# A change to a kernel

A Trainium2 kernel in raw Bass. Each change is traced through the code before it is run; then its result is given, and at the end why.

## The inputs

The reference program's inputs, by name, type and shape:

~~~text
x: float32 [6250, 256]
src: int32 [100000]
dst: int32 [100000]
edge_type_64: int32 [100000]
L0_gnn_query_emb: float32 [256]
L0_gnn_Wq: float32 [256, 256]
L0_gnn_bq: float32 [256]
L0_gnn_Wk: float32 [256, 256]
L0_gnn_bk: float32 [256]
L0_gnn_Wv: float32 [256, 256]
L0_gnn_bv: float32 [256]
L0_gnn_rel_w: float32 [64, 64]
L0_gnn_Wo: float32 [256, 256]
L0_gnn_bo: float32 [256]
L0_gnn_gamma: float32 [256]
L0_gnn_beta: float32 [256]
L0_mix_Wqkv: float32 [1536, 256]
L0_mix_Wout: float32 [256, 512]
L0_mix_bout: float32 [256]
L0_ffn_W1: float32 [256, 1024]
L0_ffn_b1: float32 [1024]
L0_ffn_Wg: float32 [1024, 8]
L0_ffn_bg: float32 [8]
L0_ffn_Wd: float32 [8, 1024, 256]
L0_ffn_bd: float32 [8, 256]
~~~

## The kernel

This version passes the check below. Parts that the changes do not touch are left out, as marked.

~~~python
import itertools
from contextlib import ExitStack
import numpy as np
import concourse.bass as bass
from concourse import mybir
F32 = mybir.dt.float32
BF16 = mybir.dt.bfloat16
I32 = mybir.dt.int32
ALU = mybir.AluOpType
ACT = mybir.ActivationFunctionType
AX_X = mybir.AxisListType.X
P = 128
C = 256
KC = C // P
N = 6250
E = 100000
QUAD = 4
NBLK = 52
NPAD = NBLK * P
XBLK = NBLK + 2
RBLK = 49
PBLK = 50
H, D = 4, 64
NREL = 64
MH, MD = 8, 64
MI = MH * MD
HID = 1024
HC = HID // P
NEXP = 8
EPS = 1e-5
WCAT = 3 * C + 2 * MI
TS_ROWS = 104
TS_COLS = 8
# ... lines 34 to 37 left out
    def __init__(self, eng, sem, base=0):
        self.eng, self.sem, self.base, self.n = eng, sem, base, 0
# ... lines 40 to 44 left out
def rows(ap, k):
    return ap.rearrange("(k p) f -> p k f", k=k)
def stage_weights(nc, A, M, R):
    with ExitStack() as ctx:
        sb = lambda name, shape, dt=F32: ctx.enter_context(nc.sbuf_tensor(name, shape, dt))
        sem = lambda name: ctx.enter_context(nc.semaphore(name))
# ... lines 51 to 64 left out
        wcat, bias = M["wcat"], M["bias"]
# ... lines 66 to 149 left out
def stage_project(nc, A, M, R):
    with ExitStack() as ctx:
        sb = lambda name, shape, dt=F32: ctx.enter_context(nc.sbuf_tensor(name, shape, dt))
        ps = lambda name, shape: ctx.enter_context(nc.psum_tensor(name, shape, F32))
        sem = lambda name: ctx.enter_context(nc.semaphore(name))
# ... lines 155 to 158 left out
        mv = sb("pmv", [P, 2])
# ... lines 160 to 176 left out
        t_ps = ps("pt_ps", [P, KC, P])
# ... lines 178 to 189 left out
        S = {n: sem("p_" + n) for n in names.split()}
        wcat, bias, q3 = M["wcat"], M["bias"], M["q3"]
# ... lines 192 to 195 left out
        TURNS = PBLK // 2
# ... lines 197 to 352 left out
            def turn(w, n):
                pe.wait_ge(S["xn_ready"], n + 1)
                pe.wait_ge(S["xnt_ready"], n)
                for k in range(KC):
                    ins = nc.tensor.transpose(t_ps[:, k, :], xn[:, w, k * P:(k + 1) * P], M["ident"][:])
                ins.then_inc(S["turned"], 1)
# ... lines 359 to 366 left out
                ins = nc.tensor.transpose(t_ps[:, k, :], xn[:, 0, k * P:(k + 1) * P], M["ident"][:])
# ... lines 368 to 385 left out
        sb = lambda name, shape, dt=F32: ctx.enter_context(nc.sbuf_tensor(name, shape, dt))
        sem = lambda name: ctx.enter_context(nc.semaphore(name))
# ... lines 388 to 413 left out
        S = {n: sem("t_" + n) for n in names.split()}
# ... lines 415 to 503 left out
SLOTS = 16
HALF = SLOTS // 2
GROUPS = 4
GROUP = SLOTS // GROUPS
TURNS_E = T // SLOTS
def stage_scores(nc, A, M, R):
    with ExitStack() as ctx:
        sb = lambda name, shape, dt=F32: ctx.enter_context(nc.sbuf_tensor(name, shape, dt))
        sem = lambda name: ctx.enter_context(nc.semaphore(name))
        kv = sb("s_kv", [P, SLOTS, 2 * C])
        index = sb("s_index", [P, GROUPS, GROUP], I32)
        local = sb("s_local", [P, 2, HALF * P], BF16)
        kind = sb("s_kind", [P, 2, GROUP * P], BF16)
# ... lines 517 to 519 left out
        part = sb("s_part", [P, 2, HALF, H])
        q_ps = [ctx.enter_context(nc.psum_tensor(f"s_q_ps{b}", [P, GROUP, C], F32)) for b in range(2)]
        rel_ps = [ctx.enter_context(nc.psum_tensor(f"s_rel_ps{b}", [P, 2 * GROUP, D], F32)) for b in range(2)]
        gathered = [sem(f"s_gathered{g}") for g in range(GROUPS)]
# ... lines 524 to 526 left out
        S = {n: sem("s_" + n) for n in names.split()}
# ... lines 528 to 580 left out
        def _(pool):
            with pool.Fori(0, TURNS_E) as i:
                for g in range(GROUPS):
# ... lines 584 to 588 left out
                    for b in range(GROUP):
                        last = g == GROUPS - 1
                        nc.gpsimd.indirect_dma_start(out=kv[:, g * GROUP + b, 0:C if last else 2 * C], out_offset=None,
                                                     in_=R["kv"].rearrange("n (a c) -> (n a) c", a=2) if last else R["kv"],
                                                     in_offset=bass.IndirectOffsetOnAxis(ap=index[:, g, b:b + 1], axis=0)
# ... lines 594 to 631 left out
        def _(pe):
            at_block = [pe.alloc_register(f"s_at{u}") for u in range(SLOTS)]
            with pe.Fori(0, TURNS_E) as i:
                regs = load_row(pe, at_block, M["blk"][0:1, bass.ds(i * SLOTS, SLOTS)], RBLK - 1)
                for g in range(GROUPS):
# ... lines 637 to 641 left out
                    for u in range(GROUP):
# ... lines 643 to 647 left out
                        half = slice(b * NREL, (b + 1) * NREL)
# ... lines 649 to 652 left out
def stage_softmax(nc, A, M, R):
    with ExitStack() as ctx:
        sb = lambda name, shape, dt=F32: ctx.enter_context(nc.sbuf_tensor(name, shape, dt))
        sem = lambda name: ctx.enter_context(nc.semaphore(name))
# ... lines 657 to 672 left out
        bank = [ctx.enter_context(nc.psum_tensor(f"m_bank{b}", [P, 4, P], F32)) for b in range(4)]
# ... lines 674 to 681 left out
        S = {n: sem("m_" + n) for n in names.split()}
# ... lines 683 to 719 left out
                ins = nc.tensor.transpose(small[0:H, j, 0:TS_ROWS], ends[:, j, :], M["ident"][0:TS_ROWS, 0:TS_ROWS])
# ... lines 721 to 723 left out
                ins = nc.tensor.transpose(small[0:TS_ROWS, j, 0:H], carry[:, j, :], M["ident"][0:H, 0:H])
# ... lines 725 to 808 left out
AGG = C + H
def stage_aggregate(nc, A, M, R):
    with ExitStack() as ctx:
        sb = lambda name, shape, dt=F32: ctx.enter_context(nc.sbuf_tensor(name, shape, dt))
        sem = lambda name: ctx.enter_context(nc.semaphore(name))
# ... lines 814 to 817 left out
        index = sb("a_index", [P, GROUP], I32)
# ... lines 819 to 824 left out
        S = {n: sem("a_" + n) for n in names.split()}
        POOL_TILES = (range(0, GROUP), range(GROUP, HALF))
        ACT_TILES = (range(GROUP, HALF), range(0, GROUP))
        sums = M["sums"]
# ... lines 829 to 842 left out
        def _(act):
# ... lines 844 to 848 left out
            with act.Fori(0, TURNS_E) as i:
                for h in range(2):
# ... lines 851 to 854 left out
                    nc.scalar.copy(ex[:, h].rearrange("p u h -> p (u h)"),
                                   M["scores"][:, bass.ds(hh, 1), :].rearrange("p a c -> p (a c)")).then_inc(S["ex_ready"], 1)
# ... lines 857 to 869 left out
        def _(pool):
            nc.gpsimd.memset(sums[:], 0.0).then_inc(S["zeroed"], 1)
            pool.wait_ge(S["started"], 1)
            def gather(turn):
                pool.wait_ge(S["index_ready"], turn + 1)
                pool.nop(nofuse=True)
                for b in range(GROUP):
                    nc.gpsimd.indirect_dma_start(out=v[:, 1, GROUP + b, :], out_offset=None,
                                                 in_=R["kv"].rearrange("n (a c) -> (n a) c", a=2),
                                                 in_offset=bass.IndirectOffsetOnAxis(ap=index[:, b:b + 1], axis=0)
                                                 ).then_inc(tail_in, 16)
# ... lines 881 to 902 left out
        def _(dve):
# ... lines 904 to 915 left out
            def add(h, i, regs):
                for u in range(HALF):
# ... lines 918 to 922 left out
                    at = (sums, odd)[u % 2][:, bass.ds(regs[h * HALF + u], 1), :].rearrange("p a c -> p (a c)")
                    nc.vector.tensor_tensor(at, at, sum_ps[u][:], ALU.add).then_inc(S["added"], 1)
# ... lines 925 to 929 left out
            with dve.Fori(0, TURNS_E - 1) as i:
                prepare(1, i * 2 + 1)
                regs = row(i)
# ... lines 933 to 936 left out
            regs = row(i)
# ... lines 938 to 957 left out
def load_row(eng, regs, row, most):
    eng.load(regs, row)
# ... lines 960 to 965 stand in the diff
        ps = lambda name, shape: ctx.enter_context(nc.psum_tensor(name, shape, F32))
        sem = lambda name: ctx.enter_context(nc.semaphore(name))
        wo = sb("n_wo", [P, KC, C])
        bo = sb("n_bo", [P, C])
# ... lines 970 to 977 stand in the diff
        xnt = sb("n_xnt", [P, 2, QUAD, KC * P])
# ... lines 979 to 986 stand in the diff
        rstd = sb("n_rstd", [P, 2, QUAD])
        wg = sb("h_wg", [P, HC, LANES])
        bg = sb("h_bg", [P, NEXP])
        fold = sb("h_fold", [P, NEXP])
        ht = sb("h_ht", [P, HC, QUAD * P])
        lt = sb("h_lt", [P, QUAD * P])
        swap_ps = [ps(f"n_swap_ps{b}", [P, 2, KC * P]) for b in range(2)]
        y_ps = ps("n_y_ps", [P, QUAD, C])
        h_ps = [ps(f"h_h_ps{b}", [P, QUAD * P]) for b in range(2)]
        l_ps = ps("h_l_ps", [P, QUAD * P])
        z_ps = ps("h_z_ps", [P, QUAD, NEXP])
        fixed_in = sem("n_fixed_in")
# ... lines 999 to 1028 stand in the diff
                sp.dma_start(xn[:, w, 0:n], quad(R["xn"], q)).then_inc(rest_in[w], 16)
                sp.dma_start(x[:, w, 0:n], quad(A["x"], q)).then_inc(rest_in[w], 16)
            load_v(0)
            sp.dma_start(wo[:], rows(A["L0_gnn_Wo"], KC)).then_inc(fixed_in, 16)
# ... lines 1033 to 1040 stand in the diff
            sp.wait_ge(S["padded"], 1)
# ... lines 1042 to 1057 stand in the diff
            nc.gpsimd.tensor_tensor(beta[:], beta[:], bout[:], ALU.add).then_inc(S["bias_ready"], 1)
            pool.wait_ge(S["bias_ready"], 1)
# ... lines 1060 to 1080 left out
            for s in range(NQ + 1):
                if s < NQ:
                    prepare_rest(s)
                if s + 1 < NQ:
                    prepare_v(s + 1)
                if s >= 1:
# ... lines 1087 to 1098 stand in the diff
                    act.wait_ge(S["h_done"], q * HC + c + 1)
                    if q >= 1 and c == 0:
# ... lines 1101 to 1107 stand in the diff
                act.wait_ge(S[f"mv{j}_ready"], q * QUAD + n)
# ... lines 1109 to 1122 stand in the diff
                    deviation(s - 2, 1)
# ... lines 1124 to 1136 stand in the diff
            graph = Steps(dve, S["g_steps"])
            second = Steps(dve, S["s_steps"])
# ... lines 1139 to 1142 left out
            nc.vector.tensor_reduce(fold[:], M["ident"][:].rearrange("p (j e) -> p e j", e=LANES)[:, 0:NEXP, :], AX_X,
                                    ALU.add).then_inc(S["folded"], 1)
            nc.vector.memset(M["logits"][:, RBLK:, :], 0.0).then_inc(S["rest_set"], 1)
# ... lines 1146 to 1150 left out
            def statistics(st, src, j, n):
                for b in range(n):
                    st.mark(nc.vector.bn_stats(stats[:, j, b, :], src[:, b, :]))
                st.settle()
                for b in range(n):
                    nc.vector.bn_aggr(mv[:, j, b, :], stats[:, j, b, :]).then_inc(S[f"mv{j}_ready"], 1)
# ... lines 1157 to 1160 left out
            def messages(q):
                w, n = q % 2, full(q)
                at = sums[:, q * QUAD:q * QUAD + n, 0:C]
                part = at.rearrange("p b (h d) -> p b h d", d=D)
# ... lines 1165 to 1168 left out
                nc.vector.tensor_tensor(v[:, w, 0:n], v[:, w, 0:n], at, ALU.add).then_inc(S["msg_ready"], 1)
            def graph_moments(q):
                w, n = q % 2, full(q)
                dve.wait_ge(S["y_done"], q + 1)
                dve.wait_ge(S["xn_ready"], q + 1)
                nc.vector.tensor_tensor(y[:, w, 0:n], y_ps[:, 0:n], xn[:, w, 0:n], ALU.add).then_inc(S["y_sum"], 1)
                dve.wait_ge(S["y_sum"], q + 1)
                statistics(graph, y[:, w], 0, n)
            def graph_norm(q):
                w, n = q % 2, full(q)
                inverse(graph, 0, q, n)
                for b in range(n):
                    ins = nc.vector.tensor_scalar(y[:, w, b, :], y[:, w, b, :], mv[:, 0, b, 0:1], rstd[:, 0, b:b + 1],
                                                  ALU.subtract, ALU.mult)
                ins.then_inc(S["y_normed"], 1)
# ... lines 1184 to 1201 stand in the diff
                n = full(q) * P
                dve.wait_ge(S["high_done"], q + 1)
                nc.vector.tensor_copy(lt[:, 0:n], l_ps[:, 0:n]).then_inc(S["l_copied"], 1)
            def read_logits(q):
                n = full(q)
                dve.wait_ge(S["l_done"], q + 1)
                nc.vector.tensor_tensor(M["logits"][:, q * QUAD:q * QUAD + n, :], z_ps[:, 0:n, :],
                                        bg[:, None, :].broadcast_to([P, n, NEXP]), ALU.add).then_inc(S["z_read"], 1)
# ... lines 1210 to 1224 left out
            dve.wait_ge(S["z_read"], NQ)
            dve.wait_ge(S["rest_set"], 1)
        @block.tensor
        def _(pe):
            pe.wait_ge(fixed_in, 80)
            def swap_bank(n):
# ... lines 1231 to 1239 stand in the diff
                                                      src[:, b, k * P:(k + 1) * P], M["ident"][:])
# ... lines 1241 to 1249 stand in the diff
                    for k in range(KC):
                        ins = nc.tensor.matmul(y_ps[:, b, :], turned[:, b, k * P:(k + 1) * P], wo[:, k, :],
                                               start=(k == 0), stop=(k == KC - 1))
                ins.then_inc(S["y_done"], 1)
# ... lines 1254 to 1260 stand in the diff
                                                   M["z"][:, k, :], start=(k == 0), stop=(k == KC - 1))
# ... lines 1262 to 1278 stand in the diff
                    pe.wait_ge(S["l_copied"], q)
                n = full(q) * P
                for j in range(HALF_C):
                    c = half * HALF_C + j
                    ins = nc.tensor.matmul(l_ps[j * LANES:(j + 1) * LANES, 0:n], wg[:, c, :], ht[:, c, 0:n],
                                           start=(half == 0), stop=(half == 1), skip_group_check=True)
                ins.then_inc(S[done], 1)
# ... lines 1286 to 1292 left out
            pe.wait_ge(S["gate_in"], 64)
            pe.wait_ge(S["folded"], 1)
            for s in range(NQ + 4):
                run = 0 <= s - 3 < NQ
                if s < NQ:
                    turn_messages(s)
# ... lines 1299 to 1320 stand in the diff
        sb = lambda name, shape, dt=F32: ctx.enter_context(nc.sbuf_tensor(name, shape, dt))
        sem = lambda name: ctx.enter_context(nc.semaphore(name))
        largest = sb("r_largest", [P, NBLK])
        prob = sb("r_prob", [P, NBLK, NEXP])
# ... lines 1325 to 1331 left out
        before = sb("r_before", [P, NEXP, NBLK])
# ... lines 1333 to 1349 left out
        expert = sb("r_expert", [P, NTILE])
# ... lines 1351 to 1355 left out
        CHUNK = 7
        chunks = range(0, RBLK, CHUNK)
        S = {n: sem("r_" + n) for n in names.split()}
        block = ctx.enter_context(nc.Block())
        @block.sync
        def _(sp):
            for e in range(NEXP):
                sp.dma_start(M["wd"][:, e], rows(A["L0_ffn_Wd"][e], HC)).then_inc(S["experts_in"], 16)
            sp.dma_start(M["bd"][:].rearrange("p e n -> p (e n)"), A["L0_ffn_bd"].rearrange("(a e) n -> a (e n)", a=1)
                         .broadcast_to([P, NEXP * C])).then_inc(S["experts_in"], 16)
            sp.wait_ge(S["experts_in"], 16 * (1 + NEXP))
# ... lines 1367 to 1388 left out
        def _(dve):
# ... lines 1390 to 1394 left out
            then(nc.vector.tensor_reduce(largest[:], M["logits"][:], AX_X, ALU.max))
            nc.vector.tensor_tensor(prob[:], M["logits"][:], by_node(largest), ALU.subtract).then_inc(S["shifted"], 1)
# ... lines 1397 to 1439 left out
            for lo in chunks:
                part = slice(lo, lo + CHUNK)
# ... lines 1442 to 1447 left out
            dve.wait_ge(S["tiles_hot"], len(chunks))
# ... lines 1449 to 1452 left out
            nc.vector.tensor_scalar(M["expert"][:], expert[0:1, :], -1.0, None, ALU.add).then_inc(S["expert_ready"], 1)
            st.mark(nc.vector.memset(M["near"][:], 0))
            dve.wait_ge(S["placed"], 1)
            st.mark(nc.vector.tensor_copy(M["weight"][:], perm_ps[:, 1, :]))
# ... lines 1457 to 1460 left out
            st.mark(nc.vector.tensor_copy(M["token"][:], id_f[:]))
            then(nc.vector.tensor_scalar(M["near"][:, 0:NTILE // QUAD, :].rearrange("p t b -> p (t b)"), id_f[:],
                                         float(N - 1), None, ALU.min))
            dve.wait_ge(S["expert_ready"], 1)
        @block.tensor
        def _(pe):
# ... lines 1467 to 1471 left out
            for c, lo in enumerate(chunks):
                pe.wait_ge(S["lanes_hot"], c + 1)
                pe.wait_ge(S["weighted"], c + 1)
                for b in range(lo, lo + CHUNK):
                    ins = nc.tensor.matmul(perm_ps[:].rearrange("p k t -> p (k t)"), lane_hot[:, b, :],
                                           placed_value[:, b].rearrange("p k t -> p (k t)"),
                                           start=(b == 0), stop=(b == RBLK - 1))
            ins.then_inc(S["placed"], 1)
def stage_experts(nc, A, M, R, out):
    with ExitStack() as ctx:
# ... lines 1482 to 1502 stand in the diff
                for s in (*gathered, *scattered, *S.values()):
                    pool.sem_clear(s)
# ... lines 1505 to 1627 stand in the diff
             "lane64": sb("lane64", [P, 1]), "col": sb("col", [P, P]),
             "bound": sb("bound", [P, NBLK]), "count": sb("count", [EROWS, NBLK]),
# ... lines 1630 to 1636 stand in the diff
            M["src"] = sbe("src", [P, TS_ROWS + 2, TS_COLS])
            M["local"] = sbe("local", [P, TS_ROWS, TS_COLS])
            M["segment"] = sbe("segment", [TS_ROWS, TS_COLS * P])
            M["scores"] = sbe("scores", [P, TS_ROWS, TS_COLS * H])
            with ExitStack() as queries:
                M["q3"] = queries.enter_context(nc.sbuf_tensor("q3", [P, NBLK, 3, C], BF16))
                with ExitStack() as project:
# ... lines 1644 to 1646 left out
                    stage_weights(nc, A, M, R)
                    stage_project(nc, A, M, R)
                stage_tiles(nc, A, M, R)
# ... lines 1650 to 1656 stand in the diff
                dbg(nc, M, R)
# ... lines 1658 to 1668 left out
def kernel(**inputs):
# ... lines 1670 to 1675 left out
    src, kind = arrays.pop("src"), arrays.pop("edge_type_64")
# ... lines 1677 to 1684 left out
    ins = {name: nc.dram_tensor(f"in_{name}", a.shape, mybir.dt.from_np(a.dtype), kind="ExternalInput").ap()
           for name, a in arrays.items()}
# ... lines 1687 to 1690 left out
~~~

## The check

Each version is built for the chip and then run in the instruction-level simulator with its race detector on. The run must end, and the outputs must be finite and agree with the reference within bounds. A version can fail by a data race, a semaphore race, a deadlock, NaN or inf, wrong values, a read of memory that it has not written, or a refusal by the build. The simulator fills memory that was never written with NaN and refuses most reads of bytes that still belong to an earlier tile.

## Change 1, to the kernel above

~~~diff
--- before.py
+++ after.py
@@ -960,6 +960,7 @@
     return [eng.snap(r, min_val=0, max_val=most) for r in regs]
 NQ = NBLK // QUAD
 LANES = 32
+HALF_C = HC // 2
 def stage_nodes(nc, A, M, R):
     with ExitStack() as ctx:
         sb = lambda name, shape, dt=F32: ctx.enter_context(nc.sbuf_tensor(name, shape, dt))
@@ -970,8 +971,8 @@
         gamma = sb("n_gamma", [P, C])
         beta = sb("n_beta", [P, C])
         bout = sb("n_bout", [P, C])
-        rden = sb("n_rden", [P, NBLK, H])
-        none = sb("n_none", [P, NBLK])
+        rden = sb("n_rden", [P, RBLK, H])
+        none = sb("n_none", [P, RBLK])
         v = sb("n_v", [P, 2, QUAD, C])
         x = sb("n_x", [P, 2, QUAD, C])
         xn = sb("n_xn", [P, 2, QUAD, C])
@@ -979,8 +980,12 @@
         y = sb("n_y", [P, 2, QUAD, C])
         z = sb("n_z", [P, 2, QUAD, C])
         turned = sb("n_turned", [P, QUAD, KC * P])
-        out = sb("n_out", [P, 2, QUAD, 2 * C])
+        x1 = sb("n_x1", [P, 2, QUAD, C])
+        x2 = sb("n_x2", [P, QUAD, C])
         x2t = sb("n_x2t", [P, 2, QUAD, KC * P])
+        hid = sb("h_hid", [P, 2, QUAD, HALF_C * P])
+        w1 = sb("h_w1", [P, KC, HID])
+        b1 = sb("h_b1", [P, HC])
         stats = sb("n_stats", [P, 2, QUAD, 6])
         mv = sb("n_mv", [P, 2, QUAD, 2])
         std = sb("n_std", [P, 2, QUAD])
@@ -999,30 +1004,37 @@
         v_in = [sem(f"n_v_in{w}") for w in range(2)]
         rest_in = [sem(f"n_rest_in{w}") for w in range(2)]
         stored = [sem(f"n_stored{w}") for w in range(2)]
+        hid_out = [sem(f"h_hid_out{w}") for w in range(2)]
         names = ("den_steps bias_ready v_ready xn_ready x_ready scaled msg_ready y_done y_sum y_normed y_scaled "
                  "x1_ready x2_ready mv0_ready mv1_ready std0_ready std1_ready g_steps s_steps swap_done swap_copied h_done gelu_done low_done "
                  "high_done l_copied l_done z_read padded gate_in folded rest_set")
         S = {n: sem("n_" + n) for n in names.split()}
         sums = M["sums"]
-        HALF_C = HC // 2
         full = lambda q: min(QUAD, RBLK - q * QUAD)
         halves = lambda q: [range(lo, min(lo + 2, full(q))) for lo in range(0, full(q), 2)]
-        swaps = list(itertools.accumulate([0] + [len(halves(s - d)) for s in range(NQ + 2) for d in range(3)
-                                                 if 0 <= s - d < NQ]))
-        kinds = [(s - d, d) for s in range(NQ + 2) for d in range(3) if 0 <= s - d < NQ]
-        swap_no = lambda q, d: swaps[kinds.index((q, d))]
+        uses = []
+        for step in range(NQ + 4):
+            here = lambda lag: 0 <= step - lag < NQ
+            uses += [("messages", step, m) for m in range(len(halves(step)))] if here(0) else []
+            uses += [("tokens", step - 4, c) for c in range(6, HC)] if here(4) else []
+            uses += [("mixer", step - 1, m) for m in range(len(halves(step - 1)))] if here(1) else []
+            uses += [("tokens", step - 3, c) for c in range(HALF_C)] if here(3) else []
+            uses += [("x2", step - 2, m) for m in range(len(halves(step - 2)))] if here(2) else []
+            uses += [("tokens", step - 3, c) for c in range(HALF_C, 6)] if here(3) else []
+        use_no = {use: n for n, use in enumerate(uses)}
+        after = lambda kind, q: use_no[kind, q, (HC if kind == "tokens" else len(halves(q))) - 1] + 1
         block = ctx.enter_context(nc.Block())
         quad = lambda ap, q: ap[q * QUAD * P:(q * QUAD + full(q)) * P, :].rearrange("(b p) c -> p b c", p=P)
         @block.sync
         def _(sp):
             def load_v(q):
                 if q >= 2:
-                    sp.wait_ge(S["swap_done"], swap_no(q - 2, 0) + len(halves(q - 2)))
+                    sp.wait_ge(S["swap_done"], after("messages", q - 2))
                 sp.dma_start(v[:, q % 2, 0:full(q)], quad(R["kv"][:, C:], q)).then_inc(v_in[q % 2], 16)
             def load_rest(q):
                 w, n = q % 2, full(q)
                 if q >= 2:
-                    sp.wait_ge(S["swap_done"], swap_no(q - 2, 1) + len(halves(q - 2)))
+                    sp.wait_ge(S["swap_done"], after("mixer", q - 2))
                     sp.wait_ge(S["y_scaled"], 2 * (q - 1))
                 sp.dma_start(xnt[:, w, 0:n], R["xnt"][q * QUAD:q * QUAD + n].rearrange("b p n -> p b n")
                              ).then_inc(rest_in[w], 16)
@@ -1033,8 +1045,8 @@
             for tile, name in ((bo, "L0_gnn_bo"), (gamma, "L0_gnn_gamma"), (beta, "L0_gnn_beta"), (bout, "L0_mix_bout")):
                 sp.dma_start(tile[:], A[name].rearrange("(a n) -> a n", a=1).broadcast_to([P, C])).then_inc(fixed_in, 16)
             load_rest(0)
-            sp.dma_start(M["w1"][:], rows(A["L0_ffn_W1"], KC)).then_inc(S["gate_in"], 16)
-            sp.dma_start(M["b1"][:], A["L0_ffn_b1"].rearrange("(c p) -> p c", p=P),
+            sp.dma_start(w1[:], rows(A["L0_ffn_W1"], KC)).then_inc(S["gate_in"], 16)
+            sp.dma_start(b1[:], A["L0_ffn_b1"].rearrange("(c p) -> p c", p=P),
                          allow_slow_non_contiguous=True).then_inc(S["gate_in"], 16)
             sp.dma_start(bg[:], A["L0_ffn_bg"].rearrange("(a n) -> a n", a=1).broadcast_to([P, NEXP])
                          ).then_inc(S["gate_in"], 16)
@@ -1042,16 +1054,25 @@
             sp.dma_start(wg[:, :, 0:NEXP], rows(A["L0_ffn_Wg"], HC)).then_inc(S["gate_in"], 16)
             load_v(1)
             load_rest(1)
-            for s in range(1, NQ + 2):
+            def store_hidden(q, half):
+                sp.wait_ge(S["swap_copied"], use_no["tokens", q, half * HALF_C + HALF_C - 1] + 1)
+                lo = C + half * HALF_C * P
+                sp.dma_start(quad(R["xh"][:, lo:lo + HALF_C * P], q), hid[:, half, 0:full(q)]).then_inc(hid_out[half], 16)
+            for s in range(1, NQ + 4):
                 if s + 1 < NQ:
                     load_v(s + 1)
                     load_rest(s + 1)
-                if s >= 2:
+                if s >= 4:
+                    store_hidden(s - 4, 1)
+                if 0 <= s - 2 < NQ:
                     q = s - 2
-                    sp.wait_ge(S["x2_ready"], q + 1)
-                    sp.dma_start(quad(R["x12"], q), out[:, q % 2, 0:full(q)]).then_inc(stored[q % 2], 16)
+                    sp.wait_ge(S["x1_ready"], q + 1)
+                    sp.dma_start(quad(R["xh"][:, 0:C], q), x1[:, q % 2, 0:full(q)]).then_inc(stored[q % 2], 16)
+                if 0 <= s - 3 < NQ:
+                    store_hidden(s - 3, 0)
             for w in range(2):
                 sp.wait_ge(stored[w], 16 * ((NQ + 1 - w) // 2))
+                sp.wait_ge(hid_out[w], 16 * NQ)
         @block.gpsimd
         def _(pool):
             pool.wait_ge(fixed_in, 80)
@@ -1087,12 +1108,21 @@
                     scale(s - 1)
         @block.scalar
         def _(act):
-            def swap_copy(q, d, to):
-                for k, part in enumerate(halves(q)):
-                    n = swap_no(q, d) + k
+            def swap_copy(kind, q, to):
+                for m, part in enumerate(halves(q)):
+                    n = use_no[kind, q, m]
                     act.wait_ge(S["swap_done"], n + 1)
                     nc.scalar.copy(to[:, part.start:part.stop, :], swap_ps[n % 2][:, 0:len(part), :]
                                    ).then_inc(S["swap_copied"], 1)
+            def tokens_copy(q, c):
+                n, half = use_no["tokens", q, c], c // HALF_C
+                at = c % HALF_C * P
+                if q >= 1:
+                    act.wait_ge(hid_out[half], 16 * q)
+                act.wait_ge(S["swap_done"], n + 1)
+                nc.scalar.copy(hid[:, half, 0:full(q), at:at + P],
+                               swap_ps[n % 2][:].rearrange("p a (u n) -> p (a u) n", n=P)[:, 0:full(q), :]
+                               ).then_inc(S["swap_copied"], 1)
             def gelu(q, chunks):
                 n = full(q) * P
                 for c in chunks:
@@ -1101,7 +1131,9 @@
                         act.wait_ge(S["low_done"], q)
                     if q >= 1 and c == HALF_C:
                         act.wait_ge(S["high_done"], q)
-                    nc.scalar.activation(ht[:, c, 0:n], h_ps[c % 2][:, 0:n], ACT.Gelu, bias=M["b1"][:, c:c + 1]
+                    if q >= 1:
+                        act.wait_ge(S["swap_done"], use_no["tokens", q - 1, c] + 1)
+                    nc.scalar.activation(ht[:, c, 0:n], h_ps[c % 2][:, 0:n], ACT.Gelu, bias=b1[:, c:c + 1]
                                          ).then_inc(S["gelu_done"], 1)
             def deviation(q, j):
                 n = full(q)
@@ -1109,14 +1141,17 @@
                 nc.scalar.activation(std[:, j, 0:n], mv[:, j, 0:n, 1], ACT.Sqrt, bias=M["eps"][:]
                                      ).then_inc(S[f"std{j}_ready"], 1)
             act.wait_ge(S["gate_in"], 64)
-            for s in range(NQ + 3):
-                run = 0 <= s - 3
+            for s in range(NQ + 4):
+                run = 0 <= s - 3 < NQ
                 if s < NQ:
                     if s >= 1:
                         act.wait_ge(S["y_done"], s)
-                    swap_copy(s, 0, turned)
-                if run:
-                    gelu(s - 3, range(0, 2))
+                    swap_copy("messages", s, turned)
+                for c in range(2):
+                    if run:
+                        gelu(s - 3, range(c, c + 1))
+                    if s >= 4:
+                        tokens_copy(s - 4, 6 + c)
                 if 0 <= s - 1 < NQ:
                     deviation(s - 1, 0)
                 if 0 <= s - 2 < NQ:
@@ -1124,13 +1159,17 @@
                 if 0 <= s - 1 < NQ:
                     if s >= 3:
                         act.wait_ge(S["x1_ready"], s - 2)
-                    swap_copy(s - 1, 1, z[:, (s - 1) % 2])
+                    swap_copy("mixer", s - 1, z[:, (s - 1) % 2])
                 if run:
-                    gelu(s - 3, range(2, 6))
+                    for c in range(2, 6):
+                        gelu(s - 3, range(c, c + 1))
+                        tokens_copy(s - 3, c - 2)
                 if 0 <= s - 2 < NQ:
-                    swap_copy(s - 2, 2, x2t[:, s % 2])
+                    swap_copy("x2", s - 2, x2t[:, s % 2])
                 if run:
-                    gelu(s - 3, range(6, HC))
+                    for c in range(6, HC):
+                        gelu(s - 3, range(c, c + 1))
+                        tokens_copy(s - 3, c - 2)
         @block.vector
         def _(dve):
             st = Steps(dve, S["den_steps"])
@@ -1184,18 +1223,19 @@
             def second_moments(q):
                 w, n = q % 2, full(q)
                 dve.wait_ge(S["y_scaled"], q * 2 + 2)
-                dve.wait_ge(S["swap_copied"], swap_no(q, 1) + len(halves(q)))
+                dve.wait_ge(S["swap_copied"], after("mixer", q))
                 if q >= 2:
                     dve.wait_ge(stored[w], q // 2 * 16)
-                    dve.wait_ge(S["swap_done"], swap_no(q - 2, 2) + len(halves(q - 2)))
-                nc.vector.tensor_tensor(out[:, w, 0:n, 0:C], z[:, w, 0:n], y[:, w, 0:n], ALU.add).then_inc(S["x1_ready"], 1)
+                nc.vector.tensor_tensor(x1[:, w, 0:n], z[:, w, 0:n], y[:, w, 0:n], ALU.add).then_inc(S["x1_ready"], 1)
                 dve.wait_ge(S["x1_ready"], q + 1)
-                statistics(second, out[:, w, :, 0:C], 1, n)
+                statistics(second, x1[:, w], 1, n)
             def second_norm(q):
                 w, n = q % 2, full(q)
                 inverse(second, 1, q, n)
+                if q >= 1:
+                    dve.wait_ge(S["swap_done"], after("x2", q - 1))
                 for b in range(n):
-                    ins = nc.vector.tensor_scalar(out[:, w, b, C:], out[:, w, b, 0:C], mv[:, 1, b, 0:1],
+                    ins = nc.vector.tensor_scalar(x2[:, b, :], x1[:, w, b, :], mv[:, 1, b, 0:1],
                                                   rstd[:, 1, b:b + 1], ALU.subtract, ALU.mult)
                 ins.then_inc(S["x2_ready"], 1)
             def copy_logits(q):
@@ -1231,9 +1271,9 @@
                 if n >= 2:
                     pe.wait_ge(S["swap_copied"], n - 1)
                 return swap_ps[n % 2]
-            def turn(q, d, src):
+            def turn(kind, q, src):
                 for m, part in enumerate(halves(q)):
-                    bank = swap_bank(swap_no(q, d) + m)
+                    bank = swap_bank(use_no[kind, q, m])
                     for b in part:
                         for k in range(KC):
                             ins = nc.tensor.transpose(bank[:, b - part.start, k * P:(k + 1) * P],
@@ -1241,9 +1281,9 @@
                     ins.then_inc(S["swap_done"], 1)
             def turn_messages(q):
                 pe.wait_ge(S["msg_ready"], q + 1)
-                turn(q, 0, v[:, q % 2])
+                turn("messages", q, v[:, q % 2])
             def graph(q):
-                pe.wait_ge(S["swap_copied"], swap_no(q, 0) + len(halves(q)))
+                pe.wait_ge(S["swap_copied"], after("messages", q))
                 if q >= 1:
                     pe.wait_ge(S["y_sum"], q)
                 for b in range(full(q)):
@@ -1254,7 +1294,7 @@
             def mixer(q):
                 pe.wait_ge(rest_in[q % 2], (q // 2 + 1) * 48)
                 for m, part in enumerate(halves(q)):
-                    bank = swap_bank(swap_no(q, 1) + m)
+                    bank = swap_bank(use_no["mixer", q, m])
                     for b in part:
                         for k in range(KC):
                             ins = nc.tensor.matmul(bank[:, b - part.start, :], xnt[:, q % 2, b, k * P:(k + 1) * P],
@@ -1262,17 +1302,23 @@
                     ins.then_inc(S["swap_done"], 1)
             def turn_x2(q):
                 pe.wait_ge(S["x2_ready"], q + 1)
-                turn(q, 2, out[:, q % 2, :, C:])
+                turn("x2", q, x2)
             def hidden(q, chunks):
                 n = full(q)
-                pe.wait_ge(S["swap_copied"], swap_no(q, 2) + len(halves(q)))
+                pe.wait_ge(S["swap_copied"], after("x2", q))
                 for c in chunks:
                     if q * HC + c >= 2:
                         pe.wait_ge(S["gelu_done"], q * HC + c - 1)
                     for k in range(KC):
-                        ins = nc.tensor.matmul(h_ps[c % 2][:, 0:n * P], M["w1"][:, k, c * P:(c + 1) * P],
+                        ins = nc.tensor.matmul(h_ps[c % 2][:, 0:n * P], w1[:, k, c * P:(c + 1) * P],
                                                x2t[:, q % 2, 0:n, k * P:(k + 1) * P], start=(k == 0), stop=(k == KC - 1))
                     ins.then_inc(S["h_done"], 1)
+            def turn_tokens(q, c):
+                pe.wait_ge(S["gelu_done"], q * HC + c + 1)
+                bank = swap_bank(use_no["tokens", q, c])[:].rearrange("p a n -> p (a n)")
+                for b in range(full(q)):
+                    ins = nc.tensor.transpose(bank[:, b * P:(b + 1) * P], ht[:, c, b * P:(b + 1) * P], M["ident"][:])
+                ins.then_inc(S["swap_done"], 1)
             def logits(q, half, done):
                 pe.wait_ge(S["gelu_done"], q * HC + (half + 1) * HALF_C)
                 if half == 0 and q >= 1:
@@ -1299,22 +1345,29 @@
                 if run:
                     hidden(s - 3, range(0, 1))
                 if s >= 4:
+                    turn_tokens(s - 4, 6)
                     logits(s - 4, 1, "high_done")
                 if run:
                     hidden(s - 3, range(1, 2))
+                if s >= 4:
+                    turn_tokens(s - 4, 7)
                 if s < NQ:
                     graph(s)
                 if 0 <= s - 1 < NQ:
                     mixer(s - 1)
                 if run:
-                    hidden(s - 3, range(2, 6))
+                    for c in range(2, 6):
+                        hidden(s - 3, range(c, c + 1))
+                        turn_tokens(s - 3, c - 2)
                     logits(s - 3, 0, "low_done")
                 if s >= 4:
                     collect(s - 4)
                 if 0 <= s - 2 < NQ:
                     turn_x2(s - 2)
                 if run:
-                    hidden(s - 3, range(6, HC))
+                    for c in range(6, HC):
+                        hidden(s - 3, range(c, c + 1))
+                        turn_tokens(s - 3, c - 2)
 NTILE = 56
 def stage_route(nc, A, M, R):
     with ExitStack() as ctx:
@@ -1482,21 +1535,19 @@
         sb = lambda name, shape, dt=F32: ctx.enter_context(nc.sbuf_tensor(name, shape, dt))
         sem = lambda name: ctx.enter_context(nc.semaphore(name))
         token, near, weight = M["token"], M["near"], M["weight"]
-        index = sb("e_index", [P, 2, QUAD], I32)
-        to = sb("e_to", [P, 2, QUAD], I32)
-        x12 = sb("e_x12", [P, 2, QUAD, 2 * C])
-        x2t = sb("e_x2t", [P, 2, QUAD, KC * P])
+        RING = 3
+        xh = sb("e_xh", [P, RING, QUAD, C + HID])
         ht = sb("e_ht", [P, 2, HC, QUAD * P])
         y = sb("e_y", [P, QUAD, C])
         res = sb("e_res", [P, 2, QUAD, C])
-        t_ps = ctx.enter_context(nc.psum_tensor("e_t_ps", [P, QUAD, KC * P], F32))
-        h_ps = [ctx.enter_context(nc.psum_tensor(f"e_h_ps{b}", [P, QUAD * P], F32)) for b in range(4)]
-        y_ps = ctx.enter_context(nc.psum_tensor("e_y_ps", [P, QUAD, C], F32))
-        gathered = [sem(f"e_gathered{w}") for w in range(2)]
+        t_ps = [ctx.enter_context(nc.psum_tensor(f"e_t_ps{b}", [P, QUAD * P], F32)) for b in range(4)]
+        y_ps = [ctx.enter_context(nc.psum_tensor(f"e_y_ps{w}", [P, QUAD, C], F32)) for w in range(2)]
+        gathered = [sem(f"e_gathered{r}") for r in range(RING)]
         scattered = [sem(f"e_scattered{w}") for w in range(2)]
-        names = "to_ready index_ready turned copied h_done gelu_done y_done biased res_done"
+        names = "turned copied y_done biased res_done"
         S = {n: sem("e_" + n) for n in names.split()}
         TURNS = NTILE // QUAD
+        got = lambda n: 16 * QUAD * (n // RING + 1)
         with nc.Block() as fresh:
             @fresh.gpsimd
             def _(pool):
@@ -1505,123 +1556,91 @@
         block = ctx.enter_context(nc.Block())
         @block.gpsimd
         def _(pool):
-            def gather(w, n):
-                pool.wait_ge(S["index_ready"], n)
-                pool.nop(nofuse=True)
+            def gather(n):
                 for b in range(QUAD):
-                    nc.gpsimd.indirect_dma_start(out=x12[:, w, b, :], out_offset=None, in_=R["x12"],
-                                                 in_offset=bass.IndirectOffsetOnAxis(ap=index[:, w, b:b + 1], axis=0)
-                                                 ).then_inc(gathered[w], 16)
-            def scatter(w, n, done):
-                pool.wait_ge(S["to_ready"], n)
-                pool.wait_ge(S["res_done"], done)
-                pool.nop(nofuse=True)
+                    nc.gpsimd.indirect_dma_start(out=xh[:, n % RING, b, :], out_offset=None, in_=R["xh"],
+                                                 in_offset=bass.IndirectOffsetOnAxis(ap=near[:, n, b:b + 1], axis=0)
+                                                 ).then_inc(gathered[n % RING], 16)
+            def scatter(n):
+                pool.wait_ge(S["res_done"], (n + 1) * QUAD)
                 for b in range(QUAD):
-                    nc.gpsimd.indirect_dma_start(out=out, out_offset=bass.IndirectOffsetOnAxis(ap=to[:, w, b:b + 1], axis=0),
-                                                 in_=res[:, w, b, :], in_offset=None, bounds_check=N - 1, oob_is_err=False
-                                                 ).then_inc(scattered[w], 16)
-            gather(0, 1)
-            gather(1, 2)
-            with pool.Fori(0, TURNS // 2 - 1) as i:
-                for w in range(2):
-                    pool.wait_ge(S["res_done"], (i * 2 + w + 1) * QUAD)
-                    gather(w, i * 2 + w + 3)
-                    scatter(w, i * 2 + w + 1, (i * 2 + w + 1) * QUAD)
-            for w in range(2):
-                scatter(w, TURNS - 1 + w, (TURNS - 1 + w) * QUAD)
+                    t = n * QUAD + b
+                    nc.gpsimd.indirect_dma_start(out=out, out_offset=bass.IndirectOffsetOnAxis(ap=token[:, t:t + 1], axis=0),
+                                                 in_=res[:, n % 2, b, :], in_offset=None, bounds_check=N - 1, oob_is_err=False
+                                                 ).then_inc(scattered[n % 2], 16)
+            for n in range(RING):
+                gather(n)
+            for n in range(TURNS):
+                if n + RING < TURNS:
+                    pool.wait_ge(S["res_done"], (n + 1) * QUAD)
+                    gather(n + RING)
+                scatter(n)
             for w in range(2):
                 pool.wait_ge(scattered[w], 16 * QUAD * (TURNS // 2))
         @block.scalar
         def _(act):
-            for w in range(2):
-                nc.scalar.copy(index[:, w, :], near[:, w, :]).then_inc(S["index_ready"], 1)
-            with act.Fori(0, TURNS // 2) as i:
-                for w in range(2):
-                    n = i * 2 + w
-                    act.wait_ge(S["turned"], n + 1)
-                    act.nop(nofuse=True)
-                    nc.scalar.copy(x2t[:, w], t_ps[:]).then_inc(S["copied"], 1)
-                    for c in range(HC):
-                        act.wait_ge(S["h_done"], n * HC + c + 1)
-                        nc.scalar.activation(ht[:, w, c, :], h_ps[c % 4][:], ACT.Gelu, bias=M["b1"][:, c:c + 1]
-                                             ).then_inc(S["gelu_done"], 1)
-                    act.wait_ge(scattered[w], i * (16 * QUAD))
-                    act.nop(nofuse=True)
-                    nc.scalar.copy(to[:, w, :], token[:, bass.ds(n * QUAD, QUAD)]).then_inc(S["to_ready"], 1)
-                    act.wait_ge(gathered[w], (i + 1) * (16 * QUAD))
-                    act.nop(nofuse=True)
-                    nc.scalar.copy(index[:, w, :], near[:, bass.ds(n + 2, 1), :].rearrange("p a b -> p (a b)")
-                                   ).then_inc(S["index_ready"], 1)
+            for n in range(TURNS):
+                for c in range(HC):
+                    act.wait_ge(S["turned"], n * HC + c + 1)
+                    if n >= 2:
+                        act.wait_ge(S["y_done"], (n - 1) * QUAD)
+                    nc.scalar.copy(ht[:, n % 2, c, :], t_ps[c % 4][:]).then_inc(S["copied"], 1)
         @block.vector
         def _(dve):
             at_expert = [dve.alloc_register(f"e_dve{b}") for b in range(QUAD)]
-            with dve.Fori(0, TURNS // 2) as i:
-                for w in range(2):
-                    n = i * 2 + w
-                    regs = load_row(dve, at_expert, M["expert"][0:1, bass.ds(n * QUAD, QUAD)], NEXP - 1)
-                    dve.wait_ge(scattered[w], i * (16 * QUAD))
-                    for b in range(QUAD):
-                        t = n * QUAD + b
-                        dve.wait_ge(S["y_done"], n * QUAD + b // 2 * 2 + 2)
-                        dve.wait_ge(S["res_done"], n * QUAD)
-                        dve.nop(nofuse=True)
-                        nc.vector.tensor_tensor(y[:, b, :], y_ps[:, b, :],
-                                                M["bd"][:, bass.ds(regs[b], 1), :].rearrange("p a n -> p (a n)"), ALU.add
-                                                ).then_inc(S["biased"], 1)
-                        dve.wait_ge(S["biased"], t + 1)
-                        dve.wait_ge(gathered[w], (i + 1) * (16 * QUAD))
-                        dve.nop(nofuse=True)
-                        nc.vector.scalar_tensor_tensor(out=res[:, w, b, :], in0=y[:, b, :], scalar=weight[:, bass.ds(t, 1)],
-                                                       in1=x12[:, w, b, 0:C], op0=ALU.mult, op1=ALU.add
-                                                       ).then_inc(S["res_done"], 1)
+            for n in range(TURNS):
+                w = n % 2
+                regs = load_row(dve, at_expert, M["expert"][0:1, n * QUAD:(n + 1) * QUAD], NEXP - 1)
+                dve.wait_ge(gathered[n % RING], got(n))
+                if n >= 2:
+                    dve.wait_ge(scattered[w], n // 2 * (16 * QUAD))
+                if n >= 1:
+                    dve.wait_ge(S["res_done"], n * QUAD)
+                for b in range(QUAD):
+                    t = n * QUAD + b
+                    dve.wait_ge(S["y_done"], n * QUAD + b // 2 * 2 + 2)
+                    nc.vector.tensor_tensor(y[:, b, :], y_ps[w][:, b, :],
+                                            M["bd"][:, bass.ds(regs[b], 1), :].rearrange("p a n -> p (a n)"), ALU.add
+                                            ).then_inc(S["biased"], 1)
+                    dve.wait_ge(S["biased"], t + 1)
+                    nc.vector.scalar_tensor_tensor(out=res[:, w, b, :], in0=y[:, b, :], scalar=weight[:, t:t + 1],
+                                                   in1=xh[:, n % RING, b, 0:C], op0=ALU.mult, op1=ALU.add
+                                                   ).then_inc(S["res_done"], 1)
         @block.tensor
         def _(pe):
-            def turn(w, n, got):
-                pe.wait_ge(gathered[w], got)
-                pe.wait_ge(S["copied"], n)
-                for b in range(QUAD):
-                    for k in range(KC):
-                        ins = nc.tensor.transpose(t_ps[:, b, k * P:(k + 1) * P], x12[:, w, b, C + k * P:C + (k + 1) * P],
-                                                  M["ident"][:])
-                ins.then_inc(S["turned"], 1)
-            def hidden(w, n):
-                pe.wait_ge(S["copied"], n + 1)
-                for c in range(HC):
-                    pe.wait_ge(S["gelu_done"], n * HC + max(c - 3, 0))
-                    for k in range(KC):
-                        ins = nc.tensor.matmul(h_ps[c % 4][:], M["w1"][:, k, c * P:(c + 1) * P],
-                                               x2t[:, w, :, k * P:(k + 1) * P], start=(k == 0), stop=(k == KC - 1))
-                    ins.then_inc(S["h_done"], 1)
+            def turn(n, chunks):
+                for c in chunks:
+                    use = n * HC + c
+                    if use >= 4:
+                        pe.wait_ge(S["copied"], use - 3)
+                    for b in range(QUAD):
+                        ins = nc.tensor.transpose(t_ps[c % 4][:, b * P:(b + 1) * P],
+                                                  xh[:, n % RING, b, C + c * P:C + (c + 1) * P], M["ident"][:])
+                    ins.then_inc(S["turned"], 1)
             at_expert = [pe.alloc_register(f"e_pe{b}") for b in range(QUAD)]
-            def down(w, n):
-                regs = load_row(pe, at_expert, M["expert"][0:1, bass.ds(n * QUAD, QUAD)], NEXP - 1)
-                pe.wait_ge(S["gelu_done"], (n + 1) * HC)
-                pe.wait_ge(S["biased"], n * QUAD)
-                pe.nop(nofuse=True)
+            pe.wait_ge(gathered[0], got(0))
+            turn(0, range(HC))
+            for n in range(TURNS):
+                regs = load_row(pe, at_expert, M["expert"][0:1, n * QUAD:(n + 1) * QUAD], NEXP - 1)
+                pe.wait_ge(S["copied"], (n + 1) * HC)
+                if n >= 2:
+                    pe.wait_ge(S["biased"], (n - 1) * QUAD)
                 for b in range(QUAD):
                     for c in range(HC):
-                        ins = nc.tensor.matmul(y_ps[:, b, :], ht[:, w, c, b * P:(b + 1) * P],
+                        ins = nc.tensor.matmul(y_ps[n % 2][:, b, :], ht[:, n % 2, c, b * P:(b + 1) * P],
                                                M["wd"][:, bass.ds(regs[b], 1), c, :].rearrange("p a n -> p (a n)"),
                                                start=(c == 0), stop=(c == HC - 1))
                     ins.then_inc(S["y_done"], 1)
-            turn(0, 0, 16 * QUAD)
-            with pe.Fori(0, TURNS // 2 - 1) as i:
-                for w in range(2):
-                    n = i * 2 + w
-                    hidden(w, n)
-                    turn(1 - w, n + 1, (i + w + 1) * (16 * QUAD))
-                    down(w, n)
-            hidden(0, TURNS - 2)
-            turn(1, TURNS - 1, (TURNS // 2) * (16 * QUAD))
-            down(0, TURNS - 2)
-            hidden(1, TURNS - 1)
-            down(1, TURNS - 1)
+                    if n + 1 < TURNS:
+                        if b == 0:
+                            pe.wait_ge(gathered[(n + 1) % RING], got(n + 1))
+                        turn(n + 1, range(2 * b, 2 * b + 2))
 def build(nc, A, out, dbg=None):
     dram = lambda name, shape, dt=F32: nc.dram_tensor(name, shape, dt).ap()
     R = {"xn": dram("xn_d", (NPAD, C)), "xnt": dram("xnt_d", (NBLK, P, KC * P)), "kv": dram("kv_d", (PBLK * P, 2 * C)),
          "blk": dram("blk_d", (T,), I32),
          "local": dram("local_d", (TS_ROWS + 2, TS_COLS * P), BF16), "type": dram("type_d", (TS_ROWS + 2, TS_COLS * P), BF16),
-         "v": dram("v_d", (TS_ROWS, P, TS_COLS * C)), "x12": dram("x12_d", (RBLK * P, 2 * C))}
+         "v": dram("v_d", (TS_ROWS, P, TS_COLS * C)), "xh": dram("xh_d", (RBLK * P, C + HID))}
     with ExitStack() as ctx:
         sb = lambda name, shape, dt=F32: ctx.enter_context(nc.sbuf_tensor(name, shape, dt))
         M = {"ones": sb("ones", [P, P]), "eps": sb("eps", [P, 1]), "ident": sb("ident", [P, P]), "lane": sb("lane", [P, 1]),
@@ -1630,7 +1649,7 @@
              "rel3": sb("rel3", [P, 3, D], BF16),
              "dots": sb("dots", [P, MH // 2, P]),
              "blk": sb("blk", [1, T], I32),
-             "w1": sb("w1", [P, KC, HID]), "b1": sb("b1", [P, HC]), "logits": sb("logits", [P, NBLK, NEXP])}
+             "logits": sb("logits", [P, NBLK, NEXP])}
         M["softmax_steps"] = 41
         with ExitStack() as edge_part:
             sbe = lambda name, shape, dt=F32: edge_part.enter_context(nc.sbuf_tensor(name, shape, dt))
@@ -1650,7 +1669,7 @@
                 stage_scores(nc, A, M, R)
             M["z"] = sbe("z", [P, KC, C])
             stage_softmax(nc, A, M, R)
-            M["sums"] = sbe("sums", [P, NBLK, AGG])
+            M["sums"] = sbe("sums", [P, RBLK, AGG])
             stage_aggregate(nc, A, M, R)
             stage_nodes(nc, A, M, R)
             if dbg is not None:
~~~

### Trace

1. The hunks in order.
 - `HALF_C` becomes a module constant.
 - `rden`, `none` and `M["sums"]` shrink to RBLK blocks.
 - `out` splits into `x1` and `x2`. New `hid`, `w1` and `b1`, and semaphores `hid_out[0..1]`.
 - `swap_no` gives way to `use_no` and `after`.
 - SP gains `store_hidden` into `R["xh"]`.
 - ACT gains `tokens_copy` and PE gains `turn_tokens`, both through `swap_ps`.
 - DVE waits move from `second_moments` to `second_norm`.
 - The experts stage is unrolled: an `xh` ring of 3, `t_ps` of 4 banks, two `y_ps`, and no hidden matmul.
 - `R["x12"]` becomes `R["xh"]`, and the global `w1` and `b1` are gone.

2. Does the use order agree on all three sides? NQ = 13. `uses` for one step: messages, tokens(s-4) 6..7, mixer, tokens(s-3) 0..3, x2, tokens(s-3) 4..5. PE: `turn_messages`, `turn_tokens(s - 4, 6)`, `turn_tokens(s - 4, 7)`, `mixer`, tokens 0..3, `turn_x2`, tokens 4..5. ACT: messages, copies 6 and 7, mixer, 0..3, x2, 4..5. At s=3 there is no s-4 part on any side. At s=16 only tokens(12) 6..7 remain on each, since `run` is false (s-3=13). For q=12, `full` is 1 and `halves` has one part. The orders agree.

3. Are the swap banks safe? `swap_bank(n)` waits `swap_copied >= n - 1`, which covers use n-2, the last user of bank n%2. ACT waits `swap_done >= n + 1`. Each `swap_ps` tile is 2*256*4 = 2048 bytes, one bank, so PE writes and ACT reads fall in different banks. PE writes `b*P` of the flat bank; ACT reads it as `p (a u) n` with a=2, u=2, the same columns.

4. Is `ht` overwritten before its transpose? `gelu(q, c)` waits `swap_done >= use_no["tokens", q - 1, c] + 1`, plus `low_done` or `high_done` for the logits. `turn_tokens` waits `gelu_done >= q*8+c+1`. Covered both ways.

5. `hid`: `tokens_copy(q,c)` waits `hid_out[half] >= 16*q`; `store_hidden(q, half)` waits for the last copy of its half. Only one store per `hid_out` can be in flight, so no shared-count ambiguity arises. The end waits 16*13 = 208. For `stored`, w=0 gives 7 stores and w=1 gives 6, matching `(NQ + 1 - w) // 2`.

6. Can SP's order deadlock ACT? Step s, `tokens_copy(s-3, 4)` needs `store_hidden(s-4, 1)`, in SP's iteration s behind `load_rest(s + 1)`. That load waits for mixer(s-1), which PE does earlier in step s, and for `y_scaled >= 2*s`, that is scale(s-1), fed by `deviation(s - 1, 0)`, earlier on ACT. The store itself needs copy (s-4,7), also earlier. `tokens_copy(s-4, 6)` needs `store_hidden(s-5, 1)` in SP iteration s-1, whose waits all belong to step s-1 or earlier. PE's `mixer` needs copies 6 and 7, which follow gelu 0 and 1, whose `hidden` calls come first on PE. No cycle in the printed lines; the DVE call order is left out, but its moved wait names the previous step's `turn_x2`.

7. `x1[:, w]` is rewritten after `stored[w] >= q // 2 * 16`; its other readers are on DVE, earlier, and covered through `x2_ready` by the swap wait in `second_norm(q - 1)`. `x2` is single and is rewritten after `after("x2", q - 1)`; the removed swap wait protected the x2 half of `out`, and this replaces it. `x2t` parity s%2 is rewritten at step q+4, after gelu(q,7) at q+3.

8. Space in the nodes stage, near the limit, in bytes.
 - Globals: ones, ident and col 1536; eps, lane and lane64 12; bound and count 416; rel3 384; dots 2048; blk 3328 (T taken as 104*8); logits 1664. Total 9388.
 - Edge: src 3392, local 3328, segment 4096, scores 13312, z 2048, sums 49*260*4 = 50960. Total 77136.
 - Nodes: wo and the four rows 6144; rden 784; none 196; v, x, xn 24576; xnt 8192; y, z 16384; turned 4096; x1 8192; x2 4096; x2t 8192; hid 16384; w1 and b1 8224; small statistics 320; wg, bg, fold 1088; ht 16384; lt 2048. Total 125300.
 - Sum: 211824. The Trainium skill, page "SBUF — State Buffer", gives about 208 KiB usable, 212992. About 1,200 bytes remain, and rounding small tiles to 32 bytes costs under 300. With NBLK blocks the sum would be 215004, so the shrinkage is what makes it fit.

9. Do the shrunk tensors get an index past 48? The aggregate registers are bounded by `load_row`; `messages` reaches q*4+full = 49. The merge of `odd` and the `rden` lines are left out.

10. Experts, PE and ACT. `turn` waits `copied >= use - 3`, covering use-4 of the same bank. ACT waits `y_done >= (n-1)*4` before writing `ht[:, n%2]`. At n=2 that is 4, turn 0 done. In PE's iteration n=1, turn(2, 4..5) needs copies (2, 0..1), which need y_done 4, already reached. At n=13 no turn follows. No deadlock.
 PSUM: 4 + 2*2 = 8 banks. `y_ps[n%2]` waits `biased >= (n-1)*4`. DVE reads a pair after both of its groups, so PE is in another bank. The start flags of b=0 and b=1 share a bank, but the groups run one after the other, and the Trainium skill, page "PSUM — Partial Sum Buffer", says a start clears bits and not data.

11. The ring. gather(n+3) waits `res_done >= (n+1)*4`; DVE's reads of slot n%3 are done and, through `y_done` after `turn(n)`, so are PE's. `got(n)` = 64*(n//3+1); no later gather on that semaphore can start before both waits on it. `res[:, w]` is rewritten after `scattered[w] >= n//2*64`. The final wait is 64*7 = 448, the same as before.

12. Operands: `near[:, n, b:b + 1]` and `token[:, t:t + 1]` are offsets used directly; both are written in the route stage and formerly were copied to I32 tiles. Their declarations are left out. The integer memset of `near` fits I32. `R["xh"]` has 6272 rows, `near` at most 6249, and q=12 writes its one block, so every gathered column is written. The removed `nop(nofuse=True)` lines carried no increments; the waits beside them remain static or are covered.

13. Experts' space: xh 61440, ht 32768, y 4096, res 8192 make 106496; `wd` 65536, `bd` 8192 and the globals 9388 give 189612, with small route tables besides. It fits.

14. Weighing: no certain fault. The riskiest new access is ACT's overwrite of `hid` and `ht` while stores and transposes read them, closed by `act.wait_ge(hid_out[half], 16 * q)` and by the `use_no["tokens", q - 1, c] + 1` wait. Residual risk is the margin of about 1,200 bytes and the left-out declarations. The forecast is a pass.

Verdict before the run: it passes the check (chance of passing: 77 in 100).

### Result

The version passed the check. It also gave the right result on a Trainium2 chip.

## Why change 1 passed

A near version failed with a data race:

~~~text
PsumBankConflict: PSUM bank conflict (core 0): DVE READ(e_y_ps0) and the earlier PE WRITE(e_y_ps0) both use PSUM bank 4, partitions 0-31, and nothing orders them: the earlier instruction is PE instruction #7884 and engine DVE is only synchronized with PE instructions through #7870.
Prior Instruction I-8054 :  PE Matmult out=[dt.float32@e_y_ps0_set+256:[[1024, 128], [1, 256]]] in=[dt.float32@wd_set:R[PE_tmp_8052][[16384, 128], [1, 256]], dt.float32@e_ht_set+2688:[[8192, 128], [1, 128]]] start_tensor_calc=False stop_tensor_calc=False tile_size=(128, 128) tile_position=(0, 0) 
[cut]
~~~

From that version to this one:

~~~diff
--- before.py
+++ after.py
@@ -1599,5 +1599,5 @@
                 for b in range(QUAD):
                     t = n * QUAD + b
-                    dve.wait_ge(S["y_done"], t + 1)
+                    dve.wait_ge(S["y_done"], n * QUAD + b // 2 * 2 + 2)
                     nc.vector.tensor_tensor(y[:, b, :], y_ps[w][:, b, :],
                                             M["bd"][:, bass.ds(regs[b], 1), :].rearrange("p a n -> p (a n)"), ALU.add
~~~

The place most easily broken is DVE reading `y_ps` while PE fills it. One `[P, QUAD, C]` tile of fp32 takes 4096 bytes per partition, two 2 KiB banks, so b=0 and b=1 share one and b=2 and b=3 the other.

The near version waited for `t + 1`. After b=0 it let DVE read while PE went on to b=1 in the same bank. The message names this pair. `e_y_ps0_set+256` is b=1, and `e_ht_set+2688` is 5*512+128, so c=5, b=1. DVE was synchronized through #7870 and the write is #7884. The gap of 14 likely is the 8 transposes of `turn(n + 1, range(0, 2))` plus matmuls c=0 to 5, which makes #7870 the last matmul of b=0.

The passing line waits for `n * QUAD + b // 2 * 2 + 2`. That is +2 for b=0 and 1, and +4 for b=2 and 3, so both groups of a bank are finished before it is read. PE returns to that tile two turns later, behind `pe.wait_ge(S["biased"], (n - 1) * QUAD)`.

The rule comes from the message and from the Trainium skill's page on PSUM: two engines may not use one bank and quadrant at once, even at different columns. The page says hardware raises an error and data may be wrong. The near version on a chip: not run.

The trace in hindsight. The forecast was right. Step 10 decided it: "DVE reads a pair after both of its groups, so PE is in another bank", with `biased` guarding the reuse. Step 14 ranked `hid` and `ht` as the riskiest access; the near run shows the `y_ps` pair wait was at least as fragile, and step 10 had closed it.

The sums recount: 211824 bytes with about 1,200 left, and 189612 for the experts. Step 6 rests on the left-out DVE call order, step 8 on a guessed T, step 9 on left-out index lines, and step 12 on left-out declarations of `near` and `token`. The pass settles the doubts about space, deadlock and operand types for the check, and the chip run gave the right result.

To carry over. To check: when one PSUM tile holds two accumulation groups per bank and quadrant and its reader waits on a per-group count, the awaited count has to cover every group in that bank and quadrant that nothing orders after the read, not only the columns read.
